# A change to a kernel

A Trainium2 kernel in raw Bass. Each change is traced through the code before it is run; then its result is given, and at the end why.

## The inputs

From the reference program:

~~~python
kernel_name = 'mk_vit_tower_postln_d4_tok_img256_r4_822c09'
~~~

The reference program's inputs, by name, type and shape:

~~~text
x: float32 [16, 3, 96, 96]
L0_tok_W: float32 [64, 768]
L0_tok_b: float32 [64]
L0_attn_ln_w: float32 [64]
L0_attn_ln_b: float32 [64]
L0_attn_Wu: float32 [64, 128]
L0_attn_bu: float32 [128]
L0_attn_Wv: float32 [64, 128]
L0_attn_bv: float32 [128]
L0_attn_Wbase: float32 [64, 128]
L0_attn_bbase: float32 [128]
L0_attn_q_w: float32 [1, 128]
L0_attn_q_b: float32 [1, 128]
L0_attn_k_w: float32 [1, 128]
L0_attn_k_b: float32 [1, 128]
L0_attn_w_rel: float32 [2047]
L0_attn_Wo: float32 [128, 64]
L0_attn_bo: float32 [64]
L0_ffn_gate_w: float32 [64, 8]
L0_ffn_gate_b: float32 [8]
L0_ffn_w1: float32 [8, 64, 256]
L0_ffn_b1: float32 [8, 256]
L0_ffn_w2: float32 [8, 256, 64]
L0_ffn_b2: float32 [8, 64]
L1_attn_nu_log: float32 [64]
L1_attn_theta_log: float32 [64]
L1_attn_gamma_log: float32 [64]
L1_attn_B_re: float32 [64, 64]
L1_attn_B_im: float32 [64, 64]
L1_attn_C_re: float32 [64, 64]
L1_attn_C_im: float32 [64, 64]
L1_ffn_router_w: float32 [8, 64]
L1_ffn_w1: float32 [8, 64, 64]
L1_ffn_b1: float32 [8, 64]
L1_ffn_w2: float32 [8, 64, 64]
L1_ffn_b2: float32 [8, 64]
L2_attn_Wq: float32 [64, 64]
L2_attn_Wk: float32 [64, 64]
L2_attn_Wv: float32 [64, 64]
L2_attn_Wo: float32 [64, 64]
L2_ffn_gamma: float32 [64]
L2_ffn_beta: float32 [64]
L2_ffn_Wr: float32 [64, 8]
L2_ffn_br: float32 [8]
L2_ffn_W1: float32 [8, 64, 128]
L2_ffn_b1: float32 [8, 128]
L2_ffn_W2: float32 [8, 128, 64]
L2_ffn_b2: float32 [8, 64]
L3_attn_W: float32 [64, 64]
L3_ffn_W1: float32 [64, 256]
L3_ffn_b1: float32 [256]
L3_ffn_Wg: float32 [256, 8]
L3_ffn_bg: float32 [8]
L3_ffn_Wd: float32 [8, 256, 64]
L3_ffn_bd: float32 [8, 64]
~~~

## The kernel

This version passes the check below. Parts that the changes do not touch are left out, as marked.

~~~python
from contextlib import ExitStack
import numpy as np
import concourse.bass as bass
from concourse import mybir
ALU = mybir.AluOpType
ACT = mybir.ActivationFunctionType
AX = mybir.AxisListType.X
F32 = mybir.dt.float32
BF16 = mybir.dt.bfloat16
I32 = mybir.dt.int32
P = 128
IMAGES, SIDE, PATCH, CHANNELS = 16, 96, 16, 3
POS = (SIDE // PATCH) ** 2
TOK = IMAGES * POS
D = 64
HALF = TOK // 2
TT, NT = 96, HALF // 96
PER = IMAGES // 2
IN_K = CHANNELS * PATCH * PATCH // P
E = 8
CAP = -(-5 * TOK // (4 * E))
MPE = 1024
HEADS, DH, TOP = 4, 16, 8
SPAD = 40
QT = 5
FT = 5
NEG = -1.0e30
EPS = 1e-5
FMAX = 3.4028234e38
PI = float(np.pi)
WIDTHS = [
# ... lines 32 to 45 left out
OFF = {}
# ... lines 47 to 50 left out
WCOLS = _at
GROUPS = {"tok": ("tok_w", "gamma_log"), "a0": ("bu", "bo_row"), "f0": ("gate_w", "w1_0"), "f0b": ("w2_0", "w2_0"),
          "cen": ("lru_c1", "b2_2"), "r1": ("lru_b1", "w1_1"), "r2": ("wq2", "w1_2"), "r3": ("W3", "Wd")}
CONST_WIDTHS = [("ident", P), ("ident2", P), ("centre", P), ("mean", 2), ("rope_c", POS), ("rope_s", POS), ("sign", 1),
                ("first", E)]
COFF = {}
# ... lines 57 to 60 left out
CCOLS = _at
BCONST_WIDTHS = [("ones_tri", 2 * TT), ("ident", P), ("id2", D), ("selk", QT * P)]
BOFF = {}
# ... lines 64 to 67 left out
BCOLS = _at
SEL1, SEL2 = 2 * E * P, E * P
SEMS = """tok_w const bconst sels maskk patch0 patch1 patch2 patch3 patch4 patch5
# ... lines 71 to 84 left out
def tower(nc, patches, weights, consts, bconsts, sels, maskk, bias3, scratch, out):
    with ExitStack() as ctx:
        def sb(name, shape, dt=F32):
            return ctx.enter_context(nc.sbuf_tensor(name, shape, dt))
        S = {n: ctx.enter_context(nc.semaphore(n)) for n in SEMS}
        X = sb("patch_sb", [P, IN_K, TOK])
        WT = sb("weights_sb", [P, WCOLS])
        CT = sb("consts_sb", [P, CCOLS])
        BT = sb("bconsts_sb", [P, BCOLS], BF16)
        SL = sb("selectors", [P, SEL1 + SEL2], BF16)
        def w(name, rows=P, r0=0):
            a, b = OFF[name]
            return WT[r0:r0 + rows, a:b]
        def c(name, rows=P, r0=0):
            a, b = COFF[name]
            return CT[r0:r0 + rows, a:b]
        def cb(name, rows=P, r0=0):
            a, b = BOFF[name]
            return BT[r0:r0 + rows, a:b]
        HP = sb("h", [P, HALF])
        XN = sb("xn", [P, HALF])
        XC = sb("centred", [P, HALF])
        SQ = sb("squares", [P, HALF])
        SD = sb("std", [P, 4 * NT])
        WRG, BRC = sb("router2_gamma", [P, 2 * E]), sb("router2_bias", [TT, E])
        RS = sb("rstd", [TT, 4 * NT])
# ... lines 111 to 114 left out
        V = sb("v_sb", [P, 8, P])
        QP, QS, KP, KS = (sb(n, [P, TOK]) for n in ("qp", "qs", "kp", "ks"))
        QF, KF = sb("q_rot", [P, TOK]), sb("k_rot", [P, TOK])
        ST, KT = sb("s_biased", [P, 8, POS]), sb("kernel_T", [P, 8, POS])
        UC = sb("u_ctx", [P, TOK])
# ... lines 120 to 123 left out
        ohb = sb("onehot_bf", [TT, 2 * NT, E], BF16)
        comb = sb("combine", [P, 2 * NT, E])
        comb3 = sb("combine_parts", [TT, 2 * NT, 3 * E], BF16)
        CT3 = sb("combine_parts_T", [P, HALF], BF16)
        CTF = sb("combine_parts_T32", [P, HALF])
        idle_in = sb("idle_operand", [P, 512], BF16)
        RING, GRING = 8, 4
        HR = sb("hidden", [P, RING, 2, HALF])
        HG = sb("hidden_gated", [P, GRING, 2, HALF])
        RY = sb("guard_y", [P, HALF])
# ... lines 134 to 143 left out
        WC, WS = sb("lru_wc", [P, TOK]), sb("lru_ws", [P, TOK])
        QA = sb("q_parts12", [P, QT * P], BF16)
        QB = sb("q_part3_sel", [P, QT * P], BF16)
        q2b = sb("q2_tmp", [D, QT * P], BF16)
        qres = sb("q_rest", [P, QT * P])
        KB = sb("k_parts_img", [P, POS * D], BF16)
        k1f = sb("k_rest", [TT, NT * P])
        kp3 = sb("k_parts_tok", [TT, 3, NT * P], BF16)
        SC = sb("scores", [P, QT, HEADS, SPAD])
        REP = sb("scores_rest", [P, QT, HEADS, SPAD])
        PR = sb("probs", [P, QT, HEADS, 64])
        top = sb("top8", [P, QT, HEADS, 8])
        X1 = X[:, :, :].rearrange("p k t -> p (k t)")
        SE = X1[:, 0:QT * HEADS * SPAD].rearrange("p (j h s) -> p j h s", j=QT, h=HEADS)
        TE = X1[:, QT * HEADS * SPAD:QT * HEADS * (SPAD + 8)].rearrange("p (j h s) -> p j h s", j=QT, h=HEADS)
        d20 = [sb(f"row_stat{i}", [P, QT * HEADS]) for i in range(2)]
        PT = sb("probs_T", [P, 2, QT * P])
        VB = sb("v_blockdiag", [P, 2, IMAGES, 2 * DH])
        CX = sb("ctx2_sb", [P, HALF])
        XT = sb("x3_T", [P, HALF])
        E3 = sb("exp3_sb", [P, 8, POS])
        S3 = sb("s3_sb", [P, 8, POS])
        r3 = [sb(f"row3_{i}", [P, 8]) for i in range(3)]
        ET = sb("probs3_T", [POS, 8, P])
        HB = sb("h_by_image", [POS, PER, P])
        HH = HR[:, 0:2, :, :].rearrange("p c h n -> p c (h n)")
        BR = sb("bias3_rows", [65, E * D])
        BT3, BR3 = sb("bias3_bf", [65, E * D], BF16), sb("bias3_rest", [65, E * D])
        BD3 = sb("bias3_parts", [65, E * D], BF16)
        one3 = sb("ones_bf", [65, P], BF16)
        YM = X[:, :, :].rearrange("p k t -> p (k t)")[:, 0:FT * (E + 1) * D].rearrange("p (i d e) -> p i d e", e=E + 1, d=D)
        LT = sb("logits3_T", [P, P + 64])
        R = sb("residual", [P, FT, D])
        R2, ss = sb("residual_sq", [P, FT, D]), sb("square_sums", [P, FT])
        O = sb("out_sb", [P, FT, D])
        warm = sb("table_warm", [1, 32])
        PS = ctx.enter_context(nc.psum_tensor("ps", [P, 8, 512], F32))
        ZA, ZB, G, YB, MB = 0, 2, 4, 6, 7
        def two(bank, rows=P, r0=0):
            return PS[r0:r0 + rows, bank:bank + 2, 0:HALF]
        def flat2(bank, n, rows=P):
            return PS[0:rows, bank:bank + 2, :].rearrange("p b f -> p (b f)")[:, 0:n]
        def halves(ap):
            return ap.rearrange("p (h n) -> p h n", h=2)
        psY = PS[:, YB, 0:HALF]
        psVar = PS[0:TT, G, 0:2 * NT]
        psBC = PS[:, G + 1, 0:HALF]
        psBC2 = PS[:, G, 0:HALF]
        psL = PS[0:TT, MB, 0:2 * NT * E].rearrange("p (i e) -> p i e", e=E)
        psN = PS[0:TT, MB, 64:64 + 2 * NT * E].rearrange("p (i e) -> p i e", e=E)
        psCT = PS[0:6 * E, MB, 128:128 + HALF // 2].bitcast(BF16)
        def cols(t):
            return slice(t * TT, (t + 1) * TT)
        def rows(h):
            return slice(h * 64, h * 64 + 64)
        def img(b):
            return (b % 2) * 64, b // 2
        FFN = {0: (2 * E, lambda ch: ch // 2), 1: (E // 2, lambda ch: ch), 2: (E, lambda ch: ch)}
        BASE = {0: 0, 1: 2 * E, 2: 2 * E + E // 2}
        GBASE = {0: 0, 1: E, 2: E + E // 2}
        CHUNKS = 2 * E + E // 2 + E
        GATE_AT = {0: [G] * (2 * E - 4) + [ZA] * 2 + [ZB] * 2, 1: [G, ZA, ZB, G], 2: [G, ZA, G, ZB, ZA, G, ZB, ZA]}
        block = ctx.enter_context(nc.Block())
        @block.sync
        def _(sp):
            def load(group, sem):
                a, b = OFF[GROUPS[group][0]][0], OFF[GROUPS[group][1]][1]
                sp.dma_start(WT[:, a:b], weights[:, a:b]).then_inc(S[sem], 16)
            load("tok", "tok_w")
            for k in range(IN_K):
                sp.dma_start(X[:, k, :], patches[k]).then_inc(S[f"patch{k}"], 16)
            sp.dma_start(CT[:, :], consts).then_inc(S["const"], 16)
            load("a0", "w_a0")
            load("cen", "w_cen")
            load("f0", "w_f0")
            sp.dma_start(BT[:, :], bconsts).then_inc(S["bconst"], 16)
            sp.wait_ge(S["rows_zero"], 3)
            sp.dma_start(SL[0:6 * E, :], sels).then_inc(S["sels"], 16)
            load("f0b", "w_f0b")
            load("r1", "w_r1")
            sp.dma_start(KB[112:120, :], maskk).then_inc(S["maskk"], 16)
            sp.wait_ge(S["zero3"], 3)
            sp.dma_start(BR[0:65:32, :], bias3).then_inc(S["bias3"], 16)
            for g in ("r2", "r3"):
                load(g, "w_" + g)
            for part in range(3):
                sp.wait_ge(S["k_parts"], part + 1)
                sp.dma_start(scratch[part].rearrange("(g p) e -> p g e", p=TT),
                             kp3[:, part, :].rearrange("p (g e) -> p g e", e=D)).then_inc(S["k_bounce"], 16)
            sp.wait_ge(S["k_bounce"], 3 * 16)
            sp.dma_start(KB[64:64 + 3 * IMAGES, :],
                         scratch.rearrange("a (b n) e -> (a b) (n e)", b=IMAGES)).then_inc(S["k_bcast"], 16)
            for q in range(FT):
                if q < FT - 1:
                    sp.wait_ge(S["out_act"], q + 1)
                else:
                    sp.wait_ge(S["out_dve"], 1)
                if q == 0:
                    for h in range(2):
                        sp.dma_start(out[h * HALF + 2 * P:(h + 1) * HALF, :], O[32 * h:32 * h + 32, 0, :])\
                            .then_inc(S["stored"], 16)
                else:
                    at = ((q - 1) // 2) * HALF + ((q - 1) % 2) * P
                    sp.dma_start(out[at:at + P, :], O[:, q, :]).then_inc(S["stored"], 16)
            sp.wait_ge(S["stored"], 6 * 16)
        @block.gpsimd
        def _(pool):
            steps = [0]
            def link(ins):
                steps[0] += 1
                ins.then_inc(S["pool_step"], 1)
                pool.wait_ge(S["pool_step"], steps[0])
            def gates32(n):
                pool.wait_ge(S["comb_t"], n + 1)
                pool.tensor_copy(CTF[0:6 * E, :], CT3[0:6 * E, :]).then_inc(S["ctf_ready"], 1)
# ... lines 259 to 300 left out
            pool.tensor_copy(KB[0:64, :].rearrange("p (s e) -> p s e", s=POS),
                             cb("id2", 64).unsqueeze(1).to_broadcast([64, POS, D])).then_inc(S["idrep"], 1)
            pool.wait_ge(S["idrep"], 1)
            pool.tensor_copy(QB[64:120, :], cb("selk", 56, 64)).then_inc(S["idrep"], 1)
# ... lines 305 to 310 left out
            for a, b in cut:
                pool.tensor_tensor(SE[:, a:b, :, :].rearrange("p j h s -> p (j h) s"),
                                   SC[:, a:b, :, :].rearrange("p j h s -> p (j h) s"),
                                   top[:, a:b, :, 0].rearrange("p j h -> p (j h)").unsqueeze(2)
                                   .to_broadcast([P, (b - a) * HEADS, SPAD]), ALU.subtract).then_inc(S["sub2"], 1)
            pool.wait_ge(S["top_sum"], 1)
            for n, (a, b) in enumerate(cut):
# ... lines 318 to 329 left out
            link(pool.tensor_copy(BT3[64:65, :], BR3[64:65, :]))
            pool.tensor_tensor(BD3[64:65, :], BR3[64:65, :], BT3[64:65, :], ALU.subtract).then_inc(S["bias3_split"], 1)
        @block.tensor
        def _(pe):
            mm = pe.matmul
            def idle(n, bank):
                for _ in range(n):
                    mm(PS[:, bank, :], idle_in[:, 0:P], idle_in[:, :], start=True, stop=True)
            def variance(k):
                idle(2, ZA)
                pe.wait_ge(S["sq"], k + 1)
                for t in range(NT):
                    last = mm(psVar[:, 2 * t:2 * t + 2], SQ[:, cols(t)], c("mean"), start=True, stop=True)
                last.then_inc(S["var"], 1)
            def broadcast(dst, at):
                for t in range(NT):
                    for h in range(2):
                        last = mm(dst[rows(h), cols(t)], RS[:, at + 2 * t + h:at + 2 * t + h + 1].to_broadcast([TT, D]),
                                  c("ident", TT)[:, 0:TT], start=True, stop=True)
                last.then_inc(S["bc"], 1)
            def spread(k):
                bank = MB if k == 4 else ZA
                idle(1 if k in (1, 3, 4) else 3, bank)
                pe.wait_ge(S["rs"], k + 1)
                broadcast(psBC, 0)
                idle(2, bank)
            def residual(name, stop=False):
                mm(psY, c(name), HP[:, :], start=True, stop=stop, skip_group_check=True)
            def logits(n, src, weight):
                for t in range(NT):
                    last = mm(PS[0:TT, MB, 2 * E * t:2 * E * (t + 1)], src[:, cols(t)], weight, start=True, stop=True)
                last.then_inc(S["logits"], 1)
            def ffn(n, src):
# ... lines 363 to 366 left out
                def up(ch):
                    z = ZA if ch % 2 == 0 else ZB
                    if ch >= 2:
                        pe.wait_ge(S["act_out"], BASE[n] + ch - 1)
                    for h in range(2):
                        last = mm(PS[:, z + h, 0:HALF], w1[rows(h), ch, :], src[rows(h), :], start=True, stop=True)
                    last.then_inc(S["z_done"], 1)
                def gate(g, bank, after=None):
                    if after is not None:
                        pe.wait_ge(S["gated"], BASE[n] + after + 1)
                    for h in range(2):
                        last = mm(PS[:, bank + h, 0:HALF], sel[:, g, h, :], CT3[:, :], start=True, stop=True)
                    last.then_inc(S["gates"], 1)
                def down(ch):
                    pe.wait_ge(S["gated"], BASE[n] + ch + 1)
                    for h in range(2):
                        last = mm(PS[rows(h), YB, 0:HALF], w2[:, ch, :], HG[:, ch % GRING, h, :],
                                  start=False, stop=(ch == chunks - 1), skip_group_check=True)
                    last.then_inc(S["y_done"], 1)
                def bias2(start):
                    pe.wait_ge(S["ctf_ready"], n + 1)
                    if n == 2:
                        pe.wait_ge(S["hp"], 6)
                    mm(psY, w(f"b2_{n}"), CTF[:, :], start=start, stop=False, skip_group_check=True)
# ... lines 391 to 546 left out
            pe.wait_ge(S["guarded"], 1)
            mm(psY, c("centre"), RY[:, :], start=False, stop=True, skip_group_check=True).then_inc(S["acc"], 1)
            variance(2)
            spread(2)
# ... lines 551 to 601 left out
            for j in range(QT):
                for g in range(j + 1):
# ... lines 604 to 609 left out
                    mm(PS[:, n % 4, 0:keys * D], QB[0:k2, j * P:(j + 1) * P],
                       KB[0:k2, g * 8 * D:(g * 8 + keys) * D], start=False, stop=True).then_inc(S["score_mm"], 1)
                    n += 1
            pe.wait_ge(S["score_red"], n)
# ... lines 614 to 630 left out
            for b8 in range(PER):
                for pair in range(2):
                    for h in range(2):
                        src = PT[:, pair, :].rearrange("p (j h n b) -> p h b j n", j=QT, h=2, b=8)
                        last = mm(PS[h * 64 + pair * 32:h * 64 + pair * 32 + 32, MB, b8 * SPAD:(b8 + 1) * SPAD]
                                  .rearrange("p (j n) -> p j n", j=QT),
                                  VB[:, pair, h * PER + b8, :], src[:, h, b8], start=True, stop=True)
            last.then_inc(S["ctx2_done"], 1)
            idle(2, ZA)
            pe.wait_ge(S["ctx2_ready"], 1)
            mm(psY, w("wo2"), CX[:, :], start=False, stop=True, skip_group_check=True).then_inc(S["acc"], 1)
            variance(5)
            pe.wait_ge(S["wr_gam"], 1)
            pe.wait_ge(S["xc"], 6)
            logits(2, XC, WRG[:, :])
            idle(1, ZA)
            pe.wait_ge(S["rs"], 6)
            broadcast(psBC2, 2 * NT)
            broadcast(psY, 0)
# ... lines 650 to 655 left out
            pe.wait_ge(S["hp"], 7)
            mm(PS[:, ZB, 0:HALF], w("W3"), HP[:, :], start=True, stop=True).then_inc(S["x3_done"], 1)
            for b8 in range(PER):
                last = pe.transpose(PS[0:POS, G + b8 // 4, (b8 % 4) * P:(b8 % 4 + 1) * P],
                                    HP[:, b8 * POS:(b8 + 1) * POS], c("ident"))
            last.then_inc(S["h3_t"], 1)
            residual("ident")
            pe.wait_ge(S["x3_ready"], 1)
            for b8 in range(PER):
                r0 = (b8 % 2) * 64
                for h in range(2):
                    last = mm(PS[r0:r0 + POS, ZA + h, (b8 // 2) * POS:(b8 // 2 + 1) * POS],
                              XT[rows(h), b8 * POS:(b8 + 1) * POS], HP[rows(h), b8 * POS:(b8 + 1) * POS],
                              start=True, stop=True)
            last.then_inc(S["s3_done"], 1)
# ... lines 671 to 674 left out
            for q in range(8):
                last = pe.transpose(z[:, q * P:(q + 1) * P], E3[:, q, :], c("ident"))
            last.then_inc(S["p3_t"], 1)
            idle(4, G)
            pe.wait_ge(S["p3_copied"], 1)
            for b8 in range(PER):
                r0 = (b8 % 2) * 64
                for h in range(2):
                    last = mm(PS[rows(h), YB, b8 * POS:(b8 + 1) * POS], HB[:, b8, rows(h)],
                              ET[:, 4 * h + b8 // 2, r0:r0 + POS], start=False, stop=True, skip_group_check=True)
            last.then_inc(S["acc"], 1)
            variance(7)
            spread(7)
            pe.wait_ge(S["hp"], 8)
            w13 = w("w1_3").rearrange("p (c f) -> p c f", c=2)
            for ch in range(2):
                for h in range(2):
                    last = mm(PS[:, (ZA if ch == 0 else ZB) + h, 0:HALF], w13[rows(h), ch, :], HP[rows(h), :],
                              start=True, stop=True)
                last.then_inc(S["z_done"], 1)
            def n3(q):
                return 64 if q == 0 else P
            def tok3(q, ch):
                return HH[:, ch, 4 * P:TOK] if q == 0 else HH[:, ch, (q - 1) * P:q * P]
            def y3(q):
                return PS[0:n3(q), 4 if q == 0 else q - 1, :]
            for h in range(2):
                mm(PS[32 * h:32 * h + 32, YB, 0:D], HP[:, 2 * P:HALF], c("ident")[:, rows(h)], start=True, stop=True)
            for q in range(1, FT):
                last = mm(PS[:, YB, q * D:(q + 1) * D], HP[:, ((q - 1) % 2) * P:((q - 1) % 2 + 1) * P],
                          c("ident")[:, rows((q - 1) // 2)], start=True, stop=True)
            last.then_inc(S["hres"], 1)
            pe.wait_ge(S["bias3_split"], 1)
            wd = w("Wd").rearrange("p (c f) -> p c f", c=2)
            def bias(q):
                mm(y3(q), one3[:, 0:n3(q)], BD3[:, :], start=True, stop=False, skip_group_check=True)
            def part(q, ch):
                return mm(y3(q), tok3(q, ch), wd[:, ch, :], start=False, stop=(ch == 1), skip_group_check=True)
            def logits_T(ch):
                for q in range(1, FT):
                    mm(PS[32 * (q - 1):32 * (q - 1) + E, MB, 0:P], w("Wg")[:, ch * E:(ch + 1) * E], tok3(q, ch),
                       start=False, stop=(ch == 1), skip_group_check=True)
                return mm(PS[0:E, MB, P:P + 64], w("Wg")[:, ch * E:(ch + 1) * E], tok3(0, ch),
                          start=False, stop=(ch == 1), skip_group_check=True)
            bias(0)
            mm(PS[:, MB, 0:P + 64], idle_in[:, 0:P], idle_in[:, 0:P + 64], start=True, stop=False, skip_group_check=True)
            pe.wait_ge(S["h3_ready"], 2)
            logits_T(0)
            pe.wait_ge(S["h3_ready"], 4)
            logits_T(1).then_inc(S["logits3_T"], 1)
            pe.wait_ge(S["wd_c"], 2)
            part(0, 0)
            pe.wait_ge(S["logits3_in"], 1)
            mm(PS[:, G + 1, E:FT * E].rearrange("p (g e) -> p g e", e=E), LT[:, 0:P],
               c("ident").rearrange("p (g r) -> p g r", r=32)[:, :, 0:E], start=True, stop=True)
            mm(PS[0:64, G + 1, 0:E], LT[:, P:P + 64], c("ident")[:, 0:E], start=True, stop=True)\
                .then_inc(S["logits"], 1)
            part(0, 1).then_inc(S["y3_done"], 1)
            for q in range(1, FT):
                bias(q)
                part(q, 0)
                part(q, 1).then_inc(S["y3_done"], 1)
        @block.scalar
        def _(act):
            steps = [0]
            def link(ins):
                steps[0] += 1
                ins.then_inc(S["act_step"], 1)
                act.wait_ge(S["act_step"], steps[0])
            def square(k, sem, count):
                act.wait_ge(S[sem], count)
                act.activation(SQ[:, :], psY, ACT.Square).then_inc(S["sq"], 1)
                act.wait_ge(S["var"], k + 1)
                if k == 5:
                    act.activation(SD[0:TT, 2 * NT:4 * NT], psVar, ACT.Sqrt, bias=eps[0:TT, 1:2], scale=1.0 + EPS)\
                       .then_inc(S["sd"], 1)
                act.activation(SD[0:TT, 0:2 * NT], psVar, ACT.Sqrt, bias=eps[0:TT, 0:1]).then_inc(S["sd"], 1)
            tables = [0]
            def table(func):
                tables[0] += 1
                act.activation(warm[:, tables[0]:tables[0] + 1], warm[:, 0:1], func)
            def hidden(n, func, chunk):
                for ch in chunk:
                    at = BASE[n] + ch
                    act.wait_ge(S["z_done"], at + 1)
                    if at >= RING:
                        act.wait_ge(S["gated"], at - RING + 1)
                    act.activation(HR[:, at % RING, :, :], two(ZA if ch % 2 == 0 else ZB), func,
                                   bias=w(f"b1_{n}")[:, ch:ch + 1]).then_inc(S["act_out"], 1)
            act.wait_ge(S["tok_w"], 16)
            link(act.activation(par[:, 0:1], w("nu"), ACT.Exp))
# ... lines 766 to 776 left out
            act.wait_ge(S["proj_base"], 1)
            act.activation(halves(B1[:, :]), two(ZA), ACT.Silu, bias=w("bbase")).then_inc(S["silu_base"], 1)
            act.wait_ge(S["proj_base_sw"], 1)
            act.activation(halves(B2[:, :]), two(G), ACT.Silu, bias=w("bbase_sw")).then_inc(S["silu_base"], 1)
            act.wait_ge(S["silu_base"], 2)
            for dst, src, nm_ in ((QP, B1, "q_%s"), (QS, B2, "q_%s_sw"), (KP, B1, "k_%s"), (KS, B2, "k_%s_sw")):
                act.activation(dst[:, :], src[:, :], ACT.Identity, bias=w(nm_ % "b"), scale=w(nm_ % "w"))\
                   .then_inc(S["rope_in"], 1)
            act.wait_ge(S["proj_v"], 1)
            act.activation(V[:, :, :].rearrange("p q e -> p (q e)"), flat2(ZB, 8 * P), ACT.Silu)\
               .then_inc(S["silu_v"], 1)
            act.wait_ge(S["proj_u"], 1)
            act.activation(halves(U[:, :]), two(YB), ACT.Silu, bias=w("bu")).then_inc(S["silu_u"], 1)
            table(ACT.Sqrt)
            square(1, "acc", 2)
            table(ACT.Exp)
            act.wait_ge(S["exp_in"], 1)
            act.activation(ex[0:TT, :, :], t8[0][0:TT, :, :], ACT.Exp).then_inc(S["exp_out"], 1)
            act.wait_ge(S["w_f0"], 16)
# ... lines 796 to 801 left out
            hidden(1, ACT.Gelu, range(1))
            act.wait_ge(S["exp_in"], 2)
            act.activation(m6[2][0:TT, :], m6[1][0:TT, :], ACT.Tanh, scale=0.5).then_inc(S["exp_out"], 1)
            hidden(1, ACT.Gelu, range(1, E // 2))
# ... lines 806 to 809 left out
            for hp in range(2):
                for h in range(2):
                    act.activation(VB[hp * 64:hp * 64 + POS, :, h * PER:(h + 1) * PER, hp * DH:(hp + 1) * DH],
                                   PS[hp * 64:hp * 64 + POS, G + h, 0:256].rearrange("p (b a d) -> p a b d", a=2, d=DH),
                                   ACT.Copy).then_inc(S["v2_ready"], 1)
            act.wait_ge(S["top_in"], 1)
            act.activation(TE[:, :, :, :], TE[:, :, :, :], ACT.Exp).then_inc(S["top_out"], 1)
# ... lines 817 to 820 left out
            act.wait_ge(S["prob2_t"], 2)
            act.activation(PT[:, 1, :], flat2(ZB, QT * P), ACT.Copy).then_inc(S["prob2_copied"], 1)
            act.wait_ge(S["ctx2_done"], 1)
            act.activation(CX[:, :].rearrange("p (b n) -> p b n", n=POS),
                           PS[:, MB, 0:PER * SPAD].rearrange("p (b n) -> p b n", n=SPAD)[:, :, 0:POS],
                           ACT.Copy).then_inc(S["ctx2_ready"], 1)
            square(5, "acc", 5)
            table(ACT.Gelu)
            act.wait_ge(S["w_r2"], 16)
            hidden(2, ACT.Gelu, range(2))
            act.wait_ge(S["exp_in"], 3)
            act.activation(m6[2][0:TT, :], m6[1][0:TT, :], ACT.Tanh, scale=0.5).then_inc(S["exp_out"], 1)
            hidden(2, ACT.Gelu, range(2, E))
# ... lines 834 to 836 left out
            act.wait_ge(S["x3_done"], 1)
            act.activation(XT[:, :], PS[:, ZB, 0:HALF], ACT.Copy).then_inc(S["x3_ready"], 1)
            act.wait_ge(S["h3_t"], 1)
            act.activation(HB[:, :, :].rearrange("p b d -> p (b d)"), flat2(G, PER * P, POS), ACT.Copy)\
               .then_inc(S["h3_copied"], 1)
            act.wait_ge(S["exp3_in"], 1)
            act.activation(E3[:, :, :], S3[:, :, :], ACT.Exp, scale=float(D) ** -0.5).then_inc(S["exp3_out"], 1)
            table(ACT.Sqrt)
            act.wait_ge(S["p3_t"], 1)
            act.activation(ET[:, :, :].rearrange("p q t -> p (q t)"), flat2(ZB, 8 * P, POS), ACT.Copy)\
               .then_inc(S["p3_copied"], 1)
            square(7, "acc", 6)
            table(ACT.Gelu)
            act.wait_ge(S["w_r3"], 16)
            for ch in range(2):
                act.wait_ge(S["z_done"], CHUNKS + ch + 1)
                for dst, a, b in ((HH[:, ch, 0:4 * P], 0, 2 * P), (HH[:, ch, 4 * P:TOK], 2 * P, HALF)):
                    act.activation(halves(dst), two(ZA if ch == 0 else ZB)[:, :, a:b], ACT.Gelu,
                                   bias=w("b1_3")[:, ch:ch + 1]).then_inc(S["h3_ready"], 1)
            act.wait_ge(S["logits3_T"], 1)
            act.activation(LT[:, :], PS[:, MB, 0:P + 64], ACT.Copy).then_inc(S["logits3_in"], 1)
            table(ACT.Exp)
            act.wait_ge(S["exp_in"], 4)
            act.activation(ex[:, 0:FT, :], t8[0][:, 0:FT, :], ACT.Exp).then_inc(S["exp_out"], 1)
            act.wait_ge(S["hres"], 1)
            act.activation(YM[0:64, 0, :, E], PS[0:64, YB, 0:D], ACT.Copy).then_inc(S["hres_in"], 1)
            act.activation(YM[:, 1:FT, :, E], PS[:, YB, D:FT * D].rearrange("p (q d) -> p q d", d=D), ACT.Copy)\
               .then_inc(S["hres_in"], 1)
            table(ACT.Sqrt)
            def squares3(q):
                p = 64 if q == 0 else P
                act.wait_ge(S["tile3"], q + 1)
                act.activation(R2[0:p, q, :], R[0:p, q, :], ACT.Square, accum_out=ss[0:p, q:q + 1]).then_inc(S["ss"], 1)
            def root3(a, b):
                act.wait_ge(S["ss"], b)
                act.activation(SD[:, a:b], ss[:, a:b], ACT.Sqrt, bias=eps[:, 0:1], scale=1.0 / D).then_inc(S["sd"], 1)
            def out3(q):
                p = 64 if q == 0 else P
                act.activation(O[0:p, q, :], R[0:p, q, :], ACT.Copy, scale=m6[5][0:p, q:q + 1]).then_inc(S["out_act"], 1)
            for q in range(3):
                squares3(q)
            root3(0, 3)
            act.wait_ge(S["rs"], 9)
            for q in range(3):
                out3(q)
            squares3(3)
            squares3(4)
            root3(3, FT)
            act.wait_ge(S["rs"], 10)
            out3(3)
        @block.vector
        def _(dve):
            steps = [0]
            def step(ins):
                steps[0] += 1
                ins.then_inc(S["dve_step"], 1)
            def sync():
                dve.wait_ge(S["dve_step"], steps[0])
            def link(ins):
                step(ins)
                sync()
            def centre_rows(a, parts, groups, sem):
                x = WT[0:parts, a:a + groups * D].rearrange("p (g d) -> p g d", d=D)
                link(dve.tensor_reduce(csum[0:parts, 0:groups], x, AX, ALU.add))
                sums = csum[0:parts, 0:groups].unsqueeze(2).to_broadcast([parts, groups, D])
                dve.scalar_tensor_tensor(x, sums, -1.0 / D, x, ALU.mult, ALU.add).then_inc(S[sem], 1)
            def variance(k):
                dve.wait_ge(S["sq"], k + 1)
                dve.tensor_copy(XC[:, :], psY).then_inc(S["xc"], 1)
                dve.wait_ge(S["sd"], k + 1 if k < 5 else k + 2)
                n = 4 * NT if k == 5 else 2 * NT
                dve.reciprocal(RS[:, 0:n], SD[0:TT, 0:n]).then_inc(S["rs"], 1)
            def normalise(k, dst, sem, spread=psBC):
                dve.wait_ge(S["bc"], k + 1 if k < 5 else k + 2)
                dve.tensor_tensor(dst, XC[:, :], spread, ALU.mult).then_inc(S[sem], 1)
            def col(x, p, n):
                return x[0:p, 0:n].unsqueeze(2).to_broadcast([p, n, E])
            def t_(x, p, n):
                return x[0:p, 0:n, :]
            def top_first(dst, score, best, tmp, mxi, p, n):
                link(dve.tensor_tensor(t_(tmp, p, n), t_(score, p, n), col(best, p, n), ALU.is_equal))
                link(dve.tensor_tensor(t_(tmp, p, n), t_(tmp, p, n),
                                       c("first", p).unsqueeze(1).to_broadcast([p, n, E]), ALU.mult))
                link(dve.tensor_reduce(mxi[0:p, 0:n], t_(tmp, p, n), AX, ALU.max))
                link(dve.tensor_tensor(t_(dst, p, n), t_(tmp, p, n), col(mxi, p, n), ALU.is_equal))
            def split_gates(n):
                link(dve.tensor_copy(comb3[:, :, 0:E], comb[0:TT, :, :]))
                link(dve.tensor_tensor(t8[1][0:TT, :, :], comb[0:TT, :, :], comb3[:, :, 0:E], ALU.subtract))
                link(dve.tensor_copy(comb3[:, :, E:2 * E], t8[1][0:TT, :, :]))
                dve.tensor_tensor(comb3[:, :, 2 * E:3 * E], t8[1][0:TT, :, :], comb3[:, :, E:2 * E],
                                  ALU.subtract).then_inc(S["comb_split"], 1)
                dve.wait_ge(S["comb_turned"], n + 1)
                dve.tensor_copy(CT3[0:6 * E, :], psCT).then_inc(S["comb_t"], 1)
                if n == 2:
                    normalise(5, HP[:, :], "hp", psY)
            def top2(n):
                p, k = TT, 2 * NT
                link(dve.tensor_reduce(m6[0][0:p, :], lg[0:p, :, :], AX, ALU.max))
                top_first(t8[2], lg, m6[0], t8[1], m6[3], p, k)
                link(dve.scalar_tensor_tensor(lg[0:p, :, :], t8[2][0:p, :, :], NEG, lg[0:p, :, :], ALU.mult, ALU.add))
                link(dve.tensor_reduce(m6[4][0:p, :], lg[0:p, :, :], AX, ALU.max))
                dve.tensor_tensor(m6[1][0:p, :], m6[4][0:p, :], m6[0][0:p, :], ALU.subtract).then_inc(S["exp_in"], 1)
                top_first(t8[3], lg, m6[4], t8[1], m6[3], p, k)
                dve.wait_ge(S["exp_out"], n + 1)
                step(dve.tensor_scalar(m6[3][0:p, :], m6[2][0:p, :], 0.5, 0.5, ALU.mult, ALU.add))
                link(dve.tensor_scalar(m6[5][0:p, :], m6[2][0:p, :], -0.5, 0.5, ALU.mult, ALU.add))
                step(dve.tensor_tensor(t8[3][0:p, :, :], t8[3][0:p, :, :], col(m6[3], p, k), ALU.mult))
                link(dve.tensor_tensor(t8[2][0:p, :, :], t8[2][0:p, :, :], col(m6[5], p, k), ALU.mult))
                link(dve.tensor_tensor(comb[0:p, :, :], t8[2][0:p, :, :], t8[3][0:p, :, :], ALU.add))
                split_gates(n)
            def gate_hidden(n):
                chunks, gate_of = FFN[n]
                for ch in range(chunks):
                    at = BASE[n] + ch
                    dve.wait_ge(S["act_out"], at + 1)
                    if at >= GRING:
                        dve.wait_ge(S["y_done"], at - GRING + 1)
                    dve.wait_ge(S["gates"], GBASE[n] + gate_of(ch) + 1)
                    dve.tensor_tensor(HG[:, at % GRING, :, :], HR[:, at % RING, :, :], two(GATE_AT[n][ch]), ALU.mult)\
                       .then_inc(S["gated"], 1)
# ... lines 957 to 959 left out
            dve.memset(CTF[:, :], 0.0).then_inc(S["rows_zero"], 1)
            dve.memset(BD3[:, :], 0.0).then_inc(S["zero3"], 1)
            dve.memset(one3[:, :], 1.0).then_inc(S["zero3"], 1)
            dve.memset(BR[:, :], 0.0).then_inc(S["zero3"], 1)
            dve.wait_ge(S["tok_w"], 16)
# ... lines 965 to 980 left out
            def imgs(x):
                return x[:, :].rearrange("p (b n) -> p b n", b=IMAGES)
            def parity(x):
                return x[:, :].rearrange("p (q a n) -> p a q n", a=2, n=POS)
# ... lines 985 to 1012 left out
            def router(n, scaled):
                p, k = TT, 2 * NT
                dve.wait_ge(S["logits"], n + 1)
                if scaled is not None:
                    dve.wait_ge(S["rs"], scaled + 1)
                    link(dve.tensor_tensor(lg[0:p, :, :], psL, col(RS, p, k), ALU.mult))
                if n == 0:
# ... lines 1020 to 1026 left out
            def in_order(x):
                return x.rearrange("p (h t) e -> p h t e", h=2)
            def by_tile(x):
                return x.rearrange("p (t h) e -> p h t e", h=2)
# ... lines 1031 to 1033 left out
            dve.tensor_tensor(t8[0][0:TT, :, :], lg[0:TT, :, :], col(m6[0], TT, 2 * NT), ALU.subtract)\
               .then_inc(S["exp_in"], 1)
            normalise(1, HP[:, :], "hp")
            top_first(t8[2], lg, m6[0], t8[1], m6[1], TT, 2 * NT)
# ... lines 1038 to 1059 left out
            def by_image(ap):
                return ap[:, :].rearrange("p (h b n) -> p h b n", h=2, b=8)
            def over_images(tab):
                return tab[:, :].unsqueeze(1).unsqueeze(1).to_broadcast([P, 2, 8, POS])
# ... lines 1064 to 1077 left out
            dve.wait_ge(S["k_done"], 1)
            dve.wait_ge(S["rs"], 5)
            psK = PS[0:TT, ZA, 0:NT * P].rearrange("p (t h e) -> p h t e", t=NT, h=2)
            def by_half(x):
                return x.rearrange("p (h t e) -> p h t e", h=2, t=NT)
# ... lines 1083 to 1091 left out
            def slots(x, r0=0, n=P):
                return x[r0:r0 + n, :].rearrange("p (j h r) -> p h j r", j=QT, h=2)
# ... lines 1094 to 1103 left out
            dve.wait_ge(S["wr_bet_mm"], 1)
            dve.tensor_tensor(BRC[:, :], PS[0:TT, MB, 0:E], w("br", TT), ALU.add).then_inc(S["wr_bet"], 1)
            dve.wait_ge(S["bias3"], 16)
            b3 = BR[:, :].rearrange("p (d e) -> p d e", e=E)
# ... lines 1108 to 1112 left out
            for j in range(QT):
                for g in range(j + 1):
                    keys = min(8, POS - 8 * g)
                    dve.wait_ge(S["score_mm"], n + 1)
                    dve.tensor_reduce(SC[:, j, :, 8 * g:8 * g + keys].rearrange("p h s -> p s h"),
                                      PS[:, n % 4, 0:keys * D].rearrange("p (s h d) -> p s h d", h=HEADS, d=DH),
                                      AX, ALU.max).then_inc(S["score_red"], 1)
                    n += 1
            dve.wait_ge(S["score_red"], n)
# ... lines 1122 to 1126 left out
            top20 = top[:, :, :, :].rearrange("p j h s -> p (j h) s")
            dve.tensor_tensor(te20, top20, top20[:, :, 0:1].to_broadcast([P, QT * HEADS, 8]), ALU.subtract)\
               .then_inc(S["top_in"], 1)
            for j in range(QT):
                if j == 2:
                    dve.wait_ge(S["top_out"], 1)
                    link(dve.tensor_reduce(d20[0][:, :], te20, AX, ALU.add))
                    dve.reciprocal(d20[1][:, :], d20[0][:, :]).then_inc(S["top_sum"], 1)
                for h in range(HEADS):
# ... lines 1136 to 1152 left out
            variance(6)
            normalise(6, HP[:, :], "hp")
            dve.wait_ge(S["w_r3"], 16)
            dve.wait_ge(S["bias3_c"], 1)
            wd = w("Wd").rearrange("p (c d e) -> p c d e", c=2, e=E)
            wd_sums = csum[:, E:3 * E].rearrange("p (c e) -> p c e", c=2)
            step(dve.tensor_reduce(wd_sums, w("Wd").rearrange("p (c d e) -> p c e d", c=2, e=E), AX, ALU.add))
            dve.wait_ge(S["s3_done"], 1)
            s3 = PS[:, ZA:ZA + 2, 0:4 * POS].rearrange("p h (q m) -> p h q m", q=4)
            def row3(x):
                return x[:, :].rearrange("p (h q) -> p h q", h=2).unsqueeze(3).to_broadcast([P, 2, 4, POS])
            def by3(x):
                return x[:, :, :].rearrange("p (h q) m -> p h q m", h=2)
            link(dve.tensor_reduce(r3[0][:, :].rearrange("p (h q) -> p h q", h=2), s3, AX, ALU.max))
            dve.tensor_tensor(by3(S3), s3, row3(r3[0]), ALU.subtract).then_inc(S["exp3_in"], 1)
            dve.wait_ge(S["exp3_out"], 1)
            link(dve.tensor_reduce(r3[1][:, :], E3[:, :, :], AX, ALU.add))
            link(dve.reciprocal(r3[2][:, :], r3[1][:, :]))
            dve.tensor_tensor(by3(E3), by3(E3), row3(r3[2]), ALU.mult).then_inc(S["p3_ready"], 1)
            sync()
            for ch in range(2):
                dve.scalar_tensor_tensor(wd[:, ch], wd_sums[:, ch].unsqueeze(1).to_broadcast([P, D, E]), -1.0 / D,
                                         wd[:, ch], ALU.mult, ALU.add).then_inc(S["wd_c"], 1)
            variance(7)
            normalise(7, HP[:, :], "hp")
            dve.wait_ge(S["logits"], 4)
            psL3 = PS[:, G + 1, 0:FT * E].rearrange("p (i e) -> p i e", e=E)
            link(dve.tensor_tensor(lg[:, 0:FT, :], psL3, w("bg").unsqueeze(1).to_broadcast([P, FT, E]), ALU.add))
            link(dve.tensor_reduce(m6[0][:, 0:FT], lg[:, 0:FT, :], AX, ALU.max))
            dve.tensor_tensor(t8[0][:, 0:FT, :], lg[:, 0:FT, :], col(m6[0], P, FT), ALU.subtract).then_inc(S["exp_in"], 1)
            top_first(t8[2], lg, m6[0], t8[1], m6[1], P, FT)
            dve.wait_ge(S["exp_out"], 4)
            link(dve.tensor_reduce(m6[2][:, 0:FT], ex[:, 0:FT, :], AX, ALU.add))
            link(dve.reciprocal(m6[3][:, 0:FT], m6[2][:, 0:FT]))
            dve.tensor_tensor(comb[:, 0:FT, :], t8[2][:, 0:FT, :], col(m6[3], P, FT), ALU.mult).then_inc(S["comb3_done"], 1)
            dve.wait_ge(S["comb3_done"], 1)
            def rows3(q):
                return 64 if q == 0 else P
            def gated3(q):
                p = rows3(q)
                dve.wait_ge(S["y3_done"], q + 1)
                step(dve.tensor_tensor(YM[0:p, q, :, 0:E],
                                       PS[0:p, 4 if q == 0 else q - 1, :].rearrange("p (d e) -> p d e", e=E),
                                       comb[0:p, q, :].unsqueeze(1).to_broadcast([p, D, E]), ALU.mult))
            def summed3(q):
                p = rows3(q)
                dve.wait_ge(S["hres_in"], 1 if q == 0 else 2)
                sync()
                dve.tensor_reduce(R[0:p, q, :], YM[0:p, q, :, :], AX, ALU.add).then_inc(S["tile3"], 1)
            def rstd3(n, a, b):
                dve.wait_ge(S["sd"], 10 + n)
                dve.reciprocal(m6[5][:, a:b], SD[:, a:b]).then_inc(S["rs"], 1)
            for q in range(FT):
                gated3(q)
                if q == FT - 1:
                    rstd3(0, 0, 3)
                summed3(q)
            rstd3(1, 3, FT)
            dve.wait_ge(S["rs"], 10)
            dve.tensor_scalar(O[:, FT - 1, :], R[:, FT - 1, :], m6[5][:, FT - 1:FT], None, ALU.mult)\
               .then_inc(S["out_dve"], 1)
def _constants():
    cst = np.zeros((P, CCOLS), np.float32)
    bcs = np.zeros((P, BCOLS), np.float32)
    def put(dst, off, name, a, r0=0):
        s, e = off[name]
        dst[r0:r0 + a.shape[0], s:e] = a.reshape(a.shape[0], -1)
    eye, eye64 = np.eye(P, dtype=np.float32), np.eye(D, dtype=np.float32)
    put(cst, COFF, "ident", eye)
    put(cst, COFF, "ident2", 2 * eye)
    put(cst, COFF, "centre", eye - np.kron(np.eye(2), np.full((D, D), 1.0 / D)))
    put(cst, COFF, "mean", np.kron(np.eye(2), np.full((D, 1), 1.0 / D)))
    half = P // 2
    freq = 10000.0 ** (-np.arange(half) / half)
    ang = (freq[:, None] * np.arange(POS)[None, :])
    put(cst, COFF, "rope_c", np.concatenate([np.cos(ang), np.cos(ang)]))
    put(cst, COFF, "rope_s", np.concatenate([-np.sin(ang), np.sin(ang)]))
    put(cst, COFF, "sign", np.concatenate([np.ones((64, 1)), -np.ones((64, 1))]))
    put(cst, COFF, "first", np.tile(E - np.arange(E), (P, 1)))
    put(bcs, BOFF, "ones_tri", np.stack([np.ones((TT, TT)), np.triu(np.ones((TT, TT)))], 1))
    put(bcs, BOFF, "ident", eye)
    put(bcs, BOFF, "id2", np.concatenate([eye64, eye64]))
    slot = np.arange(QT * P)
    image, own = (slot % P) // 64 * PER + slot % 8, slot % 64 // 8
    real = slot // P * 8 + own < POS
    put(bcs, BOFF, "selk", np.tile((np.arange(IMAGES)[:, None] == image) & real, (3, 1)).astype(np.float32), 64)
    put(bcs, BOFF, "selk", (np.arange(8)[:, None] == own).astype(np.float32), 64 + 3 * IMAGES)
    mask = np.where(np.arange(POS)[None, :, None] % 8 > np.arange(8)[:, None, None], NEG, 0.0)
    mask = np.broadcast_to(mask, (8, POS, D)).reshape(8, POS * D)
    sel1 = np.zeros((2, 3, E, E, 2, P))
    sel2 = np.zeros((2, 3, E, E // 2, 2, P))
    for h in range(2):
        for e in range(E):
            sel1[h, :, e, e, h, :] = 1
            sel2[h, :, e, e // 2, h, (e % 2) * D:(e % 2 + 1) * D] = 1
    sels = np.concatenate([sel1.reshape(6 * E, -1), sel2.reshape(6 * E, -1)], 1)
    bf = mybir.dt.np(BF16)
    return cst, bcs.astype(bf), sels.astype(bf), np.ascontiguousarray(mask).astype(bf)
def _pack(i):
    pk = np.zeros((P, WCOLS), np.float32)
    def put(name, a, r0=0):
        s, e = OFF[name]
        pk[r0:r0 + a.shape[0], s:e] = a.reshape(a.shape[0], -1)
    def col(name, a):
        put(name, a.reshape(-1, 1))
    def both(name, a):
        put(name, a)
        put(name, a, 64)
    def diag(name, a):
        r, n = a.shape
        s, e = OFF[name]
        pk[0:r, s:s + n] = a
        pk[r:2 * r, s + n:e] = a
    def over(name, a):
        put(name, np.tile(a.reshape(1, -1), (P, 1)))
    def swap(a):
        return np.concatenate([a[..., 64:], a[..., :64]], -1)
    put("tok_w", i["L0_tok_W"].T.reshape(IN_K, P, D).transpose(1, 0, 2))
    put("tok_b_row", np.tile(i["L0_tok_b"], 2).reshape(1, -1))
# ... lines 1272 to 1290 left out
    put("bo_row", np.tile(i["L0_attn_bo"], 2).reshape(1, -1))
    def parts(name, b2):
        diag(name, np.tile(b2, (3, 1)))
# ... lines 1294 to 1329 left out
def kernel(**inputs):
# ... lines 1331 to 1336 left out
    arrays = {
# ... lines 1338 to 1343 left out
        "bias3": np.tile(i["L3_ffn_bd"].T.reshape(1, -1), (3, 1)).astype(np.float32),
    }
    nc = bacc.Bacc("TRN2", target_bir_lowering=False, num_devices=1)
    args = [nc.dram_tensor(n, a.shape, mybir.dt.from_np(a.dtype), kind="ExternalInput").ap()
            for n, a in arrays.items()]
    scratch = nc.dram_tensor("k_scratch", (3, TOK, D), BF16, kind="Internal").ap()
    out = nc.dram_tensor("out_0", (TOK, D), F32, kind="ExternalOutput").ap()
# ... lines 1351 to 1354 left out
~~~

## The check

Each version is built for the chip and then run in the instruction-level simulator with its race detector on. The run must end, and the outputs must be finite and agree with the reference within bounds. A version can fail by a data race, a semaphore race, a deadlock, NaN or inf, wrong values, a read of memory that it has not written, or a refusal by the build. The simulator fills memory that was never written with NaN and refuses most reads of bytes that still belong to an earlier tile. The race detector takes semaphore waits and drains, with what follows from them, as order. Queue order serves between TensorE's matmuls and transposes, except in the row-tile case below; on another engine it does not order a compute instruction's write after an earlier compute instruction's read, whatever the distance. It also counts as data races, when nothing orders them, two engines on one PSUM bank and 32-partition quadrant, reads included; two matmuls from different row tiles of one tiling mode into one bank and quadrant; and two Pool instructions in which different Q7 cores both read or both write the same 16 partitions, the cores being counted from each operand's start partition. A wait on an engine's compute instruction covers its earlier compute instructions. Most reads of SBUF or PSUM bytes last written under another tensor's name are refused, padding included.

## Change 1, to the kernel above

~~~diff
--- before.py
+++ after.py
@@ -172,6 +172,8 @@
         BD3 = sb("bias3_parts", [65, E * D], BF16)
         one3 = sb("ones_bf", [65, P], BF16)
         YM = X[:, :, :].rearrange("p k t -> p (k t)")[:, 0:FT * (E + 1) * D].rearrange("p (i d e) -> p i d e", e=E + 1, d=D)
+        def pieces3(q):
+            return ((0, D // 2), (D // 2, D)) if q >= FT - 2 else ((0, D),)
         LT = sb("logits3_T", [P, P + 64])
         R = sb("residual", [P, FT, D])
         R2, ss = sb("residual_sq", [P, FT, D]), sb("square_sums", [P, FT])
@@ -700,16 +702,16 @@
                 return PS[0:n3(q), 4 if q == 0 else q - 1, :]
             for h in range(2):
                 mm(PS[32 * h:32 * h + 32, YB, 0:D], HP[:, 2 * P:HALF], c("ident")[:, rows(h)], start=True, stop=True)
-            for q in range(1, FT):
-                last = mm(PS[:, YB, q * D:(q + 1) * D], HP[:, ((q - 1) % 2) * P:((q - 1) % 2 + 1) * P],
-                          c("ident")[:, rows((q - 1) // 2)], start=True, stop=True)
+            for b in range(2):
+                last = mm(PS[:, YB, D + b * P:D + (b + 1) * P], HP[:, b * P:(b + 1) * P], c("ident"),
+                          start=True, stop=True)
             last.then_inc(S["hres"], 1)
             pe.wait_ge(S["bias3_split"], 1)
             wd = w("Wd").rearrange("p (c f) -> p c f", c=2)
             def bias(q):
                 mm(y3(q), one3[:, 0:n3(q)], BD3[:, :], start=True, stop=False, skip_group_check=True)
-            def part(q, ch):
-                return mm(y3(q), tok3(q, ch), wd[:, ch, :], start=False, stop=(ch == 1), skip_group_check=True)
+            def part(q, ch, a=0, b=E * D):
+                return mm(y3(q)[:, a:b], tok3(q, ch), wd[:, ch, a:b], start=False, stop=(ch == 1), skip_group_check=True)
             def logits_T(ch):
                 for q in range(1, FT):
                     mm(PS[32 * (q - 1):32 * (q - 1) + E, MB, 0:P], w("Wg")[:, ch * E:(ch + 1) * E], tok3(q, ch),
@@ -732,8 +734,9 @@
             part(0, 1).then_inc(S["y3_done"], 1)
             for q in range(1, FT):
                 bias(q)
-                part(q, 0)
-                part(q, 1).then_inc(S["y3_done"], 1)
+                for a, b in pieces3(q):
+                    part(q, 0, a * E, b * E)
+                    part(q, 1, a * E, b * E).then_inc(S["y3_done"], 1)
         @block.scalar
         def _(act):
             steps = [0]
@@ -860,7 +863,8 @@
             act.activation(ex[:, 0:FT, :], t8[0][:, 0:FT, :], ACT.Exp).then_inc(S["exp_out"], 1)
             act.wait_ge(S["hres"], 1)
             act.activation(YM[0:64, 0, :, E], PS[0:64, YB, 0:D], ACT.Copy).then_inc(S["hres_in"], 1)
-            act.activation(YM[:, 1:FT, :, E], PS[:, YB, D:FT * D].rearrange("p (q d) -> p q d", d=D), ACT.Copy)\
+            act.activation(YM[:, 1:FT, :, E].rearrange("p (h b) d -> p h b d", b=2),
+                           PS[:, YB, D:D + 2 * P].rearrange("p (b h d) -> p h b d", b=2, h=2), ACT.Copy)\
                .then_inc(S["hres_in"], 1)
             table(ACT.Sqrt)
             def squares3(q):
@@ -876,14 +880,15 @@
             for q in range(3):
                 squares3(q)
             root3(0, 3)
+            squares3(3)
+            root3(3, 4)
             act.wait_ge(S["rs"], 9)
             for q in range(3):
                 out3(q)
-            squares3(3)
-            squares3(4)
-            root3(3, FT)
             act.wait_ge(S["rs"], 10)
             out3(3)
+            squares3(4)
+            root3(4, FT)
         @block.vector
         def _(dve):
             steps = [0]
@@ -1188,27 +1193,36 @@
             dve.wait_ge(S["comb3_done"], 1)
             def rows3(q):
                 return 64 if q == 0 else P
-            def gated3(q):
+            def gated3(q, a, b):
                 p = rows3(q)
-                dve.wait_ge(S["y3_done"], q + 1)
-                step(dve.tensor_tensor(YM[0:p, q, :, 0:E],
-                                       PS[0:p, 4 if q == 0 else q - 1, :].rearrange("p (d e) -> p d e", e=E),
-                                       comb[0:p, q, :].unsqueeze(1).to_broadcast([p, D, E]), ALU.mult))
-            def summed3(q):
+                step(dve.tensor_tensor(YM[0:p, q, a:b, 0:E],
+                                       PS[0:p, 4 if q == 0 else q - 1, a * E:b * E].rearrange("p (d e) -> p d e", e=E),
+                                       comb[0:p, q, :].unsqueeze(1).to_broadcast([p, b - a, E]), ALU.mult))
+            def summed3(q, a, b):
                 p = rows3(q)
                 dve.wait_ge(S["hres_in"], 1 if q == 0 else 2)
                 sync()
-                dve.tensor_reduce(R[0:p, q, :], YM[0:p, q, :, :], AX, ALU.add).then_inc(S["tile3"], 1)
+                ins = dve.tensor_reduce(R[0:p, q, a:b], YM[0:p, q, a:b, :], AX, ALU.add)
+                if b == D:
+                    ins.then_inc(S["tile3"], 1)
+                else:
+                    step(ins)
             def rstd3(n, a, b):
                 dve.wait_ge(S["sd"], 10 + n)
                 dve.reciprocal(m6[5][:, a:b], SD[:, a:b]).then_inc(S["rs"], 1)
+            done = 0
             for q in range(FT):
-                gated3(q)
                 if q == FT - 1:
                     rstd3(0, 0, 3)
-                summed3(q)
-            rstd3(1, 3, FT)
-            dve.wait_ge(S["rs"], 10)
+                for a, b in pieces3(q):
+                    done += 1
+                    dve.wait_ge(S["y3_done"], done)
+                    gated3(q, a, b)
+                    if q == FT - 1 and b == D:
+                        rstd3(1, 3, 4)
+                    summed3(q, a, b)
+            rstd3(2, 4, FT)
+            dve.wait_ge(S["rs"], 11)
             dve.tensor_scalar(O[:, FT - 1, :], R[:, FT - 1, :], m6[5][:, FT - 1:FT], None, ALU.mult)\
                .then_inc(S["out_dve"], 1)
 def _constants():
~~~

### Trace

1. The diff, hunk by hunk.
 - `pieces3(q)` is new: one piece (0, 64) for q = 0..2, two pieces (0, 32), (32, 64) for q = 3, 4.
 - The residual transposes for q = 1..4 become two 128-column matmuls into bank YB = 6, columns 64:320. Semaphore `hres`.
 - `part` takes a column range of `y3(q)` and of `wd`.
 - The last PE loop issues the parts per piece, with one `y3_done` increment per piece.
 - The ACT copy out of bank 6 into `YM[:, 1:FT, :, E]` gets a permuted view.
 - ACT tail: `squares3(3)` and `root3(3, 4)` move up, and `root3(4, FT)` is separate. Semaphores `tile3`, `ss`, `sd`, `rs`, `out_act`.
 - DVE tail: `gated3`, `summed3` by piece, counter `done`, a third `rstd3`, final wait at 11.

2. Residual transposes. The old q used HP block (q-1)%2 and feature half (q-1)//2, at column 64q. The new b writes columns 64+128b .. 192+128b, with feature half h at offset 64h. So q=1 is (b0,h0) at 64, q=2 is (b1,h0) at 192, q=3 is (b0,h1) at 128, and q=4 is (b1,h1) at 256. The reader uses "p (b h d) -> p h b d" on 64:320, whose address is 64+128b+64h+d. The destination "(h b)" gives q-1 = 2h+b. These are q=1:(0,0), q=2:(h0,b1), q=3:(h1,b0), q=4:(h1,b1), so the values agree. The source has three free dims (steps 64, 128, 1), and the destination steps are 1152, 576, 9. Each matmul writes 128 fp32 columns of one bank with K = M = 128. `start=True` clears only bits, and nothing in bank 6 is accumulating, because variance(7) and its readers precede `hp` 8. This hunk holds.

3. `part` with ranges. For q=0 and the defaults, a:b = 0:512, as before. For q=3, `bias(3)` writes all 512 columns of bank 2 with `start=True`, setting the bits. Parts (ch 0, 0:256) and (ch 1, 0:256) add, then (ch 0, 256:512) and (ch 1, 256:512) add. No further `start=True` reaches the bank, so every column ends as bias + ch 0 + ch 1. `wd[:, ch, a:b]` is indexed d-major (d e), so a*E:b*E selects d in a:b. The sums are numerically right.

4. `y3_done` values. q=0 gives 1, q=1 gives 2, q=2 gives 3, q=3 first piece 4, second 5, q=4 first piece 6, second 7. DVE's `done` runs over 1, 2, 3, 4, 5, 6, 7 in the same order. The counts match, and all increments come from one engine, in order.

5. Question: while DVE reads the first piece of q=3, what is PE doing? PE issues `part(3, 1, 0, 256).then_inc(S["y3_done"], 1)`, which takes the count to 4, and then at once `part(3, 0, 256, 512)` and `part(3, 1, 256, 512)`. Between them there is no `wait_ge` on PE. The output is `PS[0:128, 2, 256:512]`, bank 2, all four quadrants.
 DVE passes `dve.wait_ge(S["y3_done"], 4)` and runs `gated3(3, 0, 32)`, reading `PS[0:128, 2, 0:256]`, again bank 2 and all four quadrants. The columns are disjoint, but the bank and the quadrants are the same.
 Could another wait order them? The DVE waits in this step are `y3_done` 4, then `hres_in` 2 and its own `dve_step`. None implies that PE finished increment 5. In the other direction PE waits on nothing from DVE after `logits3_in`, `wd_c` and the earlier semaphores. So the read and the second-half writes have no order either way.
 The Trainium skill's PSUM page states that TensorE writes and VectorE reads on one bank and quadrant at once raise a collision even at disjoint columns, and that guarding must be by bank and quadrant. This pair is exactly that.

6. The same for q=4. `y3(4)` is bank 3. The increment 6 releases `gated3(4, 0, 32)` on columns 0:256, while PE goes on with `part(4, 0, 256, 512)`. DVE is held first by `rstd3(0, 0, 3)`, which waits `sd` 10, and by summing q=3, but none of these depends on PE's seventh increment. It is a second unordered pair.
 For q = 0, 1, 2 with one piece each, the read follows the last write of its bank (4, 0, 1), so the whole-bank form was safe. Before the change q = 3, 4 had the same protection.

7. ACT and DVE tail, tested for a deadlock that would precede. `sd` before the tail: k = 0..7 gives 8, plus the extra at k = 5, so 9. `root3(0,3)` makes 10, `root3(3,4)` makes 11, `root3(4,5)` makes 12, and `rstd3(n)` waits 10, 11, 12. `rs` before is 8; the three `rstd3` calls give 9, 10, 11, and the final wait is 11.
 ACT order: squares 0..2 need `tile3` 3, `squares3(3)` needs `tile3` 4, `root3(3,4)` needs `ss` 4, then `rs` 9, `rs` 10, then `squares3(4)` needs `tile3` 5.
 DVE order: `tile3` 4 comes before `rstd3(0)`, which makes `rs` 9; first piece of q=4; `rstd3(1)` waits `sd` 11, which needs only `tile3` 4; then `tile3` 5; then `rstd3(2)` waits `sd` 12, which needs `rs` 10, already given. No cycle appears.

8. Halves of R. For q=3 the first `tensor_reduce` increments `dve_step` through `step`, the second increments `tile3`. ACT's wait on `tile3` 4 covers earlier DVE instructions, so `R[:, 3, 0:32]` is covered. YM pieces: `sync()` covers each `gated3` before its sum, and the E column comes under `hres_in` 2. `SD[:, 3:4]` is written while DVE reads `SD[:, 0:3]`, and the columns are disjoint; the older read of columns 0:6 by variance(7) ended before `hp` 8, which lies upstream of this tail. Output: `out_act` reaches 4 and `out_dve` 1, as the store loop expects.

9. Weighing. Values, counts and liveness come out right. The fault met is the access pair in bank 2: TensorE writing columns 256:512 and VectorE reading columns 0:256, with nothing between them, repeated in bank 3. It does not need a particular schedule to be unordered. The forecast is a reported PSUM bank conflict, a data race.

Verdict before the run: it fails with a data race (chance of passing: 4 in 100).

### Result

The version failed with a data race.

~~~text
PsumBankConflict: PSUM bank conflict (core 0): DVE READ(ps) and the earlier PE WRITE(ps) both use PSUM bank 2, partitions 0-31, and nothing orders them: the earlier instruction is PE instruction #693 and engine DVE is only synchronized with PE instructions through #691.
Prior Instruction I-1112 :  PE Matmult out=[dt.float32@ps_set+1280:[[4096, 128], [1, 256]]] in=[dt.float32@weights_sb_set+9260:[[9516, 128], [1, 256]], dt.float32@hidden_set+832:[[4608, 128], [1, 128]]] start_tensor_calc=False stop_tensor_calc=True tile_size=(128, 128) tile_position=(0, 0)  update:S[y3_done]++1
Current Instruction I-1865 : DVE TensorTensor wait:S[y3_done]>=4 out=[dt.float32@patch_sb_set+1728:[[3456, 128], [9, 32], [1, 8]]] in=[dt.float32@ps_set+1024:[[4096, 128], [1, 256]], dt.float32@combine_set+24:[[48, 128], [0, 32], [1, 8]]] op=AluOpType.mult  update:S[dve_step]++1
~~~

## Trying a fix

Step 5 found this fault: PE #693 is `part(3, 1, 256, 512)`, and DVE, synchronized through #691 by `y3_done` 4, reads bank 2. Step 6's bank 3 pair is alike. Each second piece needs its own free bank: MB after `logits3_in`, YB after `hres_in` 2.

~~~diff
--- before.py
+++ after.py
@@ -175,4 +175,8 @@
         def pieces3(q):
             return ((0, D // 2), (D // 2, D)) if q >= FT - 2 else ((0, D),)
+        def bank3(q, a):
+            if a > 0:
+                return MB if q == FT - 2 else YB
+            return 4 if q == 0 else q - 1
         LT = sb("logits3_T", [P, P + 64])
         R = sb("residual", [P, FT, D])
@@ -699,6 +703,6 @@
             def tok3(q, ch):
                 return HH[:, ch, 4 * P:TOK] if q == 0 else HH[:, ch, (q - 1) * P:q * P]
-            def y3(q):
-                return PS[0:n3(q), 4 if q == 0 else q - 1, :]
+            def y3(q, a, b):
+                return PS[0:n3(q), bank3(q, a), a:b]
             for h in range(2):
                 mm(PS[32 * h:32 * h + 32, YB, 0:D], HP[:, 2 * P:HALF], c("ident")[:, rows(h)], start=True, stop=True)
@@ -709,8 +713,8 @@
             pe.wait_ge(S["bias3_split"], 1)
             wd = w("Wd").rearrange("p (c f) -> p c f", c=2)
-            def bias(q):
-                mm(y3(q), one3[:, 0:n3(q)], BD3[:, :], start=True, stop=False, skip_group_check=True)
+            def bias(q, a=0, b=E * D):
+                mm(y3(q, a, b), one3[:, 0:n3(q)], BD3[:, a:b], start=True, stop=False, skip_group_check=True)
             def part(q, ch, a=0, b=E * D):
-                return mm(y3(q)[:, a:b], tok3(q, ch), wd[:, ch, a:b], start=False, stop=(ch == 1), skip_group_check=True)
+                return mm(y3(q, a, b), tok3(q, ch), wd[:, ch, a:b], start=False, stop=(ch == 1), skip_group_check=True)
             def logits_T(ch):
                 for q in range(1, FT):
@@ -734,6 +738,8 @@
             part(0, 1).then_inc(S["y3_done"], 1)
             for q in range(1, FT):
-                bias(q)
                 for a, b in pieces3(q):
+                    if q == FT - 1 and a > 0:
+                        pe.wait_ge(S["hres_in"], 2)
+                    bias(q, a * E, b * E)
                     part(q, 0, a * E, b * E)
                     part(q, 1, a * E, b * E).then_inc(S["y3_done"], 1)
@@ -1197,5 +1203,5 @@
                 p = rows3(q)
                 step(dve.tensor_tensor(YM[0:p, q, a:b, 0:E],
-                                       PS[0:p, 4 if q == 0 else q - 1, a * E:b * E].rearrange("p (d e) -> p d e", e=E),
+                                       PS[0:p, bank3(q, a), a * E:b * E].rearrange("p (d e) -> p d e", e=E),
                                        comb[0:p, q, :].unsqueeze(1).to_broadcast([p, b - a, E]), ALU.mult))
             def summed3(q, a, b):
~~~

Each `y3_done` increment now follows the last write of the bank it releases. Bank 7 is free once `logits3_in` is counted, and bank 6 once both ACT copies have raised `hres_in` to 2. Those copies need `exp_in` 4 and `hres`, never `y3_done`, so no cycle forms. Each bank gets its own bias with `start=True`, and counts stay at 7. The remaining risk is a second fault in the rearranged tail that the first one hid. Chance of passing: 91 in 100.

The patched version passed the check.

The run confirms the forecast: no bank conflict, no deadlock and correct values in the check, though the patched version was not run on a chip. It cures the fault and keeps the pieces. The last half of q = 4 gives up some freedom: it waits for both ACT copies out of bank 6, which follow `exp_in` 4. Bank 4, free once `tile3` reaches 1, is another place for a second half. A bank of its own is not strictly needed: PE waiting for the DVE read of the first piece before it writes the second would order the pair too, but would give up the overlap that the pieces were meant to allow. Neither alternative was run.

## Why change 1 failed

The deciding rule, in the check and on the Trainium skill's PSUM page, is that accesses by two different engines need an order per bank and quadrant; disjoint columns do not help. Before the change, each tile's single `y3_done` increment followed the last write of its bank, so the DVE wait covered all of them.

A chip would be harmed too when the accesses overlap: that page measures a TensorE write beside a VectorE read at disjoint columns as `PSUM_COLLISION`, and colliding readers mostly get wrong data. How often this kernel would overlap is not run.

The trace in hindsight. The forecast was right, and step 5 decided it. Recounted: `y3_done` runs to 7, `sd` to 12, `rs` to 11, and the destination steps 1152, 576, 9 hold. The starting counts of 9 for `sd` and 8 for `rs` in step 7 assume the calls in left-out lines.

The patched version keeps the new residual copy, the tail order and the counts, and passes with them, which agrees with steps 2, 4, 7 and 8 as far as the check goes. The second pair, in step 6, is not named by the message, which reports one pair; the patched version does not have it, since that half moved to bank 6.

To carry over. When a matmul result is split so that its reader can start on the first part, check that the parts still to be written lie in another PSUM bank (or quadrant) or are ordered after the read, and that the earlier accesses of other engines to any newly borrowed bank are waited for.
